# A change to a kernel

A Trainium2 kernel in raw Bass. Each change is traced through the code before it is run; then its result is given, and at the end why.

## The inputs

From the reference program:

~~~python
kernel_name = 'mk_gnn_preln_d4_gnn_r32_783b6a'
~~~

The reference program's inputs, by name, type and shape:

~~~text
x: float32 [3125, 160]
src: int32 [100000]
dst: int32 [100000]
edge_attr_10: float32 [100000, 10]
edge_attr_3: float32 [100000, 3]
edge_attr_4: float32 [100000, 4]
edge_attr_64: float32 [100000, 64]
edge_attr_8: float32 [100000, 8]
node_vec1: float32 [3125, 1]
L0_gnn_W_skip0: float32 [64, 96]
L0_gnn_W_skip1: float32 [32, 32]
L0_gnn_W_nl0: float32 [64, 64]
L0_gnn_W_nl1: float32 [32, 32]
L0_gnn_W_fc1: float32 [64, 64]
L0_gnn_W_fc2: float32 [64, 224]
L0_gnn_W_out_s: float32 [96, 96]
L0_gnn_W_out_v: float32 [128, 32]
L1_gnn_W_si0: float32 [64, 64]
L1_gnn_W_si1: float32 [32, 32]
L1_gnn_W_l1_0: float32 [64, 64]
L1_gnn_W_l1_1: float32 [32, 32]
L1_gnn_W_l2_00: float32 [64, 64]
L1_gnn_W_l2_10: float32 [32, 64]
L1_gnn_W_l2_01: float32 [64, 32]
L1_gnn_W_l2_11: float32 [32, 32]
L1_gnn_W_fc1: float32 [10, 100]
L1_gnn_W_fc2: float32 [100, 192]
L2_gnn_W1: float32 [64, 64]
L2_gnn_W2: float32 [32, 64]
L2_gnn_W3: float32 [64, 32]
L2_gnn_W4: float32 [32, 32]
L2_gnn_W5: float32 [32, 32]
L2_gnn_Ws: float32 [64, 64]
L2_gnn_Wv: float32 [32, 32]
L3_gnn_W_sc_s: float32 [64, 64]
L3_gnn_W_sc_v: float32 [32, 32]
L3_gnn_W1_s: float32 [64, 64]
L3_gnn_W1_v: float32 [32, 32]
L3_gnn_W2_s: float32 [96, 64]
L3_gnn_W2_v: float32 [96, 32]
L3_gnn_W3: float32 [96, 1]
L3_gnn_fcW1: float32 [8, 64]
L3_gnn_fcW2: float32 [64, 192]
~~~

## The kernel

This version passes the check below. Parts that the changes do not touch are left out, as marked.

~~~python
import math
from contextlib import ExitStack
import concourse.bass as bass
from concourse import mybir
F32 = mybir.dt.float32
I32 = mybir.dt.int32
I16 = mybir.dt.int16
BF16 = mybir.dt.bfloat16
ALU = mybir.AluOpType
ACT = mybir.ActivationFunctionType
AX_X = mybir.AxisListType.X
DVE, POOL, SP, ACTIVATION = mybir.EngineType.DVE, mybir.EngineType.Pool, mybir.EngineType.SP, mybir.EngineType.Activation
TENSOR = mybir.EngineType.PE
P = 128
NODES, EDGES = 3125, 100000
S0, V1 = 64, 32
NF = S0 + 3 * V1
BLOCKS = -(-NODES // P)
NPAD = BLOCKS * P
BIN = 32
BINS = NPAD // BIN
PAD_NODE = -(-NODES // BIN) * BIN
COLS = -(-EDGES // P)
GT = 8
FULL_BINS = PAD_NODE // BIN
MAX_TILES = (EDGES + FULL_BINS * (P - 1)) // P + 1
HALF = GT // 2
GROUPS = -(-MAX_TILES // GT)
TILES = GROUPS * GT
SLOTS = TILES * P
# ... lines 31 to 36 stand in the diff
RING = 2
PRODS = 4
A_EF, A_SH, A_IDX, A_KEY, A_W = 0, 64, 67, 68, 69
B_10, B_8, B_4, B_IDX, B_KEY, B_W = 0, 10, 18, 22, 23, 32
N_SCALED = 12 + 3
EPS = 1e-5
STORES = 5
assert BLOCKS % STORES == 0
ENDS = (0, 6, 12, 18, 22, BLOCKS)
# ... lines 46 to 57 stand in the diff
assert WORK >= 2 * PRODS * 416 + 2 * 512
PREP_FROM = SEGMENTS[2]
VEC_CUTS = (0, SEGMENTS[1] * CHUNK, COLS)
PAD_STEP = NODES // (P * GT)
COMPACT = (1, 2, 3)
RING_COLS = 2 * GT
RECORD = 4
LAG_FL = LAG_SC + 1
RECORDS = (GROUPS + 1) * PAIRS
TILE_MASK, COLUMN_MASK = 1023, 1023
assert TILES <= TILE_MASK and COLS <= COLUMN_MASK
HALVES = -(-COLS // HALF)
IN_FLIGHT = 3
LANES = 4
assert IN_FLIGHT < LANES and GT % LANES == 0 and HALF % LANES == 0
# ... lines 73 to 78 left out
        self.sem, self.base = sem, base
def wait(eng, signal, value):
    if is_static(value) and value <= 0:
        return
    if isinstance(signal, Signal):
        eng.wait_ge(signal.sem, value + signal.base)
    else:
        eng.wait_ge(signal, value)
def pipeline(eng, n, first, last, extra, body):
    for s in range(first):
        body(s, s // 2, s % 2)
    assert (n - first - last) % 2 == 0
    with eng.Fori(0, (n - first - last) // 2) as i:
        for u in range(first, first + 2):
            body(i * 2 + u, i + u // 2, u % 2)
    for s in range(n - last, n + extra):
        body(s, s // 2, s % 2)
def pairs(eng, a, b, body):
    assert a % 2 == 0 and b % 2 == 0
    with eng.Fori(0, (b - a) // 2) as i:
        for u in range(2):
            body(i * 2 + (a + u), i + a // 2, u)
# ... lines 101 to 176 left out
        return self.normed.get(step - lag, [])
def gnn_program(nc, t):
    ctx = ExitStack()
    with ctx:
        def sb(name, shape, dt=F32):
            return ctx.enter_context(nc.sbuf_tensor(name, shape, dt))
        def sem(name):
            return ctx.enter_context(nc.semaphore(name))
        rows_dram = [nc.dram_tensor("rows_a", (SLOTS, A_W), F32).ap(),
                     nc.dram_tensor("rows_b", (TCOLS * P * P, B_W), F32).ap()]
        given_dram = nc.dram_tensor("rows_given", (P * COLS + P, B_W), F32).ap()
# ... lines 188 to 193 stand in the diff
        x = sb("x", [P, BLOCKS * NF])
        attr = sb("attr", [P, BLOCKS])
        side = sb("side", [P, BLOCKS * 192])
        acc = sb("acc", [P, BINS * 256])
        ident = sb("ident", [P, P])
        iota_bin = sb("iota_bin", [P, BIN])
        iota_bins = sb("iota_bins", [P, BINS])
        tile_bins = sb("tile_bins_row", [1, LEAD + TCOLS * P], I32)
        w1 = {0: sb("w1_0", [P, P]), 1: sb("w1_1", [P, 4, 100]), 3: sb("w1_3", [P, 2, P])}
        w2 = {0: sb("w2_0", [P, 2, 224]), 1: sb("w2_1", [P, 192]), 3: sb("w2_3", [P, 2, 192])}
        wsum = {0: sb("wsum_0", [P, 2, 4, LAYERS[0].out])}
# ... lines 205 to 208 left out
        first_node = acc[:, BINS * LAYERS[1].width:BINS * LAYERS[1].width + TCOLS * P]
        fold_at = BINS * LAYERS[1].width + TCOLS * P
        turned_w = acc[:, fold_at:fold_at + 8 * 192].rearrange("p (i c r) -> p i c r", i=8, c=2)
        onehot_at = fold_at + 8 * 192
        assert tail >= onehot_at + 2 * GT * BIN
        onehot = [acc[:, onehot_at + GT * BIN * q:onehot_at + GT * BIN * (q + 1)].rearrange("p (t b) -> p t b", t=GT) for q in range(2)]
        guide_at = onehot_at + 2 * GT * BIN
        assert guide_at % (2 * GT) == 0
        guide = acc[0:1, guide_at:guide_at + RECORDS * RECORD].bitcast(I32)
        index_at = guide_at + RECORDS * RECORD
        index_cols = -(-COLS // RING_COLS) * RING_COLS
        index = acc[:, index_at:index_at + index_cols].bitcast(I32)
        assert tail >= index_at + index_cols and LEAD + TCOLS * P >= 2 * HALVES
# ... lines 222 to 228 left out
        gath_flat = gath_all[:, :, :].rearrange("p t c -> p (t c)")
# ... lines 230 to 244 left out
        index_r = [small[:, 10 + q, 0:RING_COLS].bitcast(I32) for q in range(2)]
        flat_keys, flat_index, turned_index = (side[:, TCOLS * P * i:TCOLS * P * (i + 1)] for i in range(3))
# ... lines 247 to 254 left out
        def weight_place(n, u, h):
            return weight_banks(n, u)[h], 224 * h if n == 1 else 0
        used = [0]
        def carve(words):
            a = used[0]
            used[0] += words
            assert used[0] <= BINS * 256
            return acc[:, a:a + words]
        even = COLS + COLS % 2
        stage = [[carve(CHUNK * w) for _ in range(2)] for w in (A_W, B_W)]
        pos_r = [carve(CHUNK).bitcast(I32) for _ in range(2)]
        blank = [carve(GT * w) for w in (A_W, B_W)]
# ... lines 267 to 272 stand in the diff
        key_next = carve(COLS).bitcast(I32)
        key_f = carve(COLS)
        int_a, int_b = carve(COLS).bitcast(I32), carve(COLS).bitcast(I32)
        bin_h = [carve(even // 2).bitcast(BF16)[:, 0:COLS] for _ in range(2)]
        sh = carve(3 * COLS)
        sh2 = carve(3 * COLS)
        norm = carve(COLS)
        pos_f = carve(COLS)
        tri, ones = carve(P), carve(P)
        tri_h = carve(P // 2).bitcast(BF16)
        one_at = carve(BINS).bitcast(BF16)[:, 0:2 * BINS - 1]
        ntile, first_tile, bins_f, pad, total_row = (carve(BINS) for _ in range(5))
        zero, total, tiles_of, first_slot = (carve(1) for _ in range(4))
        total_i = carve(1).bitcast(I32)
        base = [carve(COLS) for _ in range(2)]
        marks = [work[:, i * (even // 2):(i + 1) * (even // 2)].bitcast(BF16)[:, 0:COLS] for i in range(MARKS)]
        prefix = work[:, MARKS * (even // 2):MARKS * (even // 2) + COLS]
        assert MARKS * (even // 2) + COLS <= WORK
        by_tile = carve(TCOLS * BINS)
        falls = carve(1)
        tile_id, tile_bin, tile_pad, passed = (carve(TCOLS) for _ in range(4))
        tab = carve(TCOLS * 4).rearrange("p (c k) -> p c k", k=4)
        span, edge_i, some = carve(3), carve(3).bitcast(I32), carve(1)
        steps_of, advance = carve(2), carve(1)
        fours = carve(HALVES)
        rows_f, rows_i = carve(TCOLS * P), carve(TCOLS * P).bitcast(I32)
        release_row = carve(2 * HALVES).bitcast(I32)
        reached = [prefix[:, i * (HALVES // 2):(i + 1) * (HALVES // 2)].bitcast(BF16) for i in range(TCOLS)]
        assert HALVES % 2 == 0 and TCOLS * HALVES // 2 <= COLS
# ... lines 302 to 316 left out
        s_chain = sem("s_chain")
# ... lines 318 to 333 left out
        s_flat = sem("s_flat")
        s_turned = sem("s_turned")
        s_index = sem("s_index")
        s_indexd = sem("s_indexd")
        s_pos = [sem(f"s_pos{o}") for o in range(2)]
        s_falls = sem("s_falls")
        s_flag_sum = sem("s_flag_sum")
        s_flag = sem("s_flag")
        s_starts = sem("s_starts")
        s_nodes_of = sem("s_nodes_of")
        s_stage = [[sem(f"s_stage{o}{q}") for q in range(2)] for o in range(2)]
        s_fill = [sem(f"s_fill{o}") for o in range(2)]
# ... lines 346 to 352 stand in the diff
        def signals(names, n):
            return {k: Signal(sem(f"s_{k}_{n}"), 0) for k in names.split()}
        s_p = [signals("stat var root rstd h side ht hts m tab td0 td1", 0)] + [signals("", n) for n in (1, 2, 3)]
        s_e = [signals("rows0 rows1" + (" zero" if n else "") + (" tr tc m1 hid w prod" if n != 2 else ""), n) for n in range(4)]
        s_c = [signals({0: "t1 sig t2"}.get(n, ""), n) for n in range(4)]
        in_lane = [16 * len(range(j, COLS, LANES)) for j in range(LANES)]
        by_column = [s_e[n] for n in COMPACT]
        for names, where, each in (("bn mean h side", s_p[1:], BLOCKS), ("ht hts m tab", (s_p[1], s_p[3]), BLOCKS),
                                   ("oh", s_e, GROUPS), ("sel", s_e, 2 * GROUPS), ("key", s_e[1:], GROUPS), ("td", s_p[1:], 16 * STORES),
                                   ("gt0 gt1 gt2 gt3", s_e[0:1], 0), ("arrived_tiles", s_e[0:1], 0),
                                   ("gc0", by_column, in_lane[0]), ("gc1", by_column, in_lane[1]), ("gc2", by_column, in_lane[2]),
                                   ("gc3", by_column, in_lane[3]), ("arrived", by_column, COLS), ("copied", by_column, -(-COLS // RING_COLS)),
# ... lines 365 to 370 left out
        s_p[1]["guess"] = Signal(sem("s_guess"), 0)
        s_newton = sem("s_newton")
        for k, first in (("root", 2), ("rstd", 1)):
            shared = sem(f"s_{k}")
            for n in range(first, 4):
                s_p[n][k] = Signal(shared, sum(len(steps[i].batches) for i in range(first - 1, n - 1)))
# ... lines 377 to 386 left out
        for half in range(2):
# ... lines 388 to 416 left out
        def rows_a(q):
            flat = rows[q][:, :, :].rearrange("p t c -> p (t c)")
            return flat[:, 0:GT * 64], flat[:, GT * 64:GT * A_W].rearrange("p (t c) -> p t c", t=GT)
        def rows_b(q):
            return rows[q][:, :, :].rearrange("p t c -> p (t c)")[:, 0:GT * B_W]
        def scratch(i):
            return small[:, i, :]
        RSTD, NMR = 0, 1
        def xj(j, n=1):
            return x[:, bass.ds(j * NF, n * NF)]
        def sj(j):
# ... lines 428 to 442 stand in the diff
                skip_runtime_bounds_check_because="bins and columns of tiles")
            bins = [nc.s_assert_within(v, 0, BINS - 1, skip_runtime_bounds_check_because="bins") for v in record[0:2]]
            return bins + list(record[2:4])
        def ring_column(column):
            return gath_flat[:, bass.ds((column & (RING_COLS - 1)) * NF, NF)]
        block = ctx.enter_context(nc.Block())
        @block.sync
        def _(sp):
            sp.dma_start(key_i[0], t["skey"]).then_inc(s_src, 16)
            sp.dma_start(sh, t["edge_attr_3"]).then_inc(s_vec, 16)
            sp.dma_start(key_i[1], t["dkey"][0:P * COLS].rearrange("(p c) -> p c", p=P)).then_inc(s_dst, 16)
            sp.dma_start(key_next, t["dkey"][1:P * COLS + 1].rearrange("(p c) -> p c", p=P)).then_inc(s_dst, 16)
            def stage_rows(c, half, q):
                wait(sp, s_scat[q], half * (16 * CHUNK))
                sp.sem_inc(s_apart["sp"], 1)
                sp.dma_start(stage[0][q], t["rows_a"][:, bass.ds(c * (CHUNK * A_W), CHUNK * A_W)]).then_inc(s_stage[0][q], 16)
            def given(c, half, q):
                if within(c, CHUNKS):
                    wait(sp, s_given[q], half * 16)
                    sp.sem_inc(s_apart["sp"], 1)
                    sp.dma_start(stage[1][q], t["rows_b"][:, bass.ds(c * (CHUNK * B_W), CHUNK * B_W)]).then_inc(s_stage[1][q], 16)
                if within(c - 1, CHUNKS):
                    wait(sp, s_fill[1], c * 2)
                    sp.sem_inc(s_apart["sp"], 1)
                    sp.dma_start(given_dram[0:P * COLS, :].rearrange("(p c) w -> p (c w)", p=P)[:, bass.ds((c - 1) * (CHUNK * B_W), CHUNK * B_W)],
                                 stage[1][1 - q]).then_inc(s_given[1 - q], 16)
            for c in range(2):
                stage_rows(c, 0, c)
# ... lines 471 to 475 left out
            sp.dma_start(flat_keys[:, 0:whole].bitcast(I32).rearrange("p (b e) -> p b e", e=P),
                         skeys[0:whole, :].rearrange("(b p) e -> p b e", p=P)).then_inc(s_skeys, 16)
            sp.dma_start(flat_keys[0:COLS - whole, whole:whole + P].bitcast(I32), skeys[whole:COLS, :]).then_inc(s_skeys, 16)
            sp.wait_ge(s_init, 16)
            step = 0
            for c in range(2, SEGMENTS[1]):
                for _ in range(GIVEN_FIRST + 1 if c == 2 else GIVEN_EACH):
                    given(step, step // 2, step % 2)
                    step += 1
                stage_rows(c, c // 2, c % 2)
            for step in range(step, CHUNKS + 1):
                given(step, step // 2, step % 2)
            def tables(n, parts):
                S, m = s_p[n], BLOCKS // STORES
                for i in parts:
                    wait(sp, S["h"] if n == 2 else S["tab"], m * (i + 1))
                    sp.dma_start(table_dram[n].rearrange("(j p) c -> p j c", p=P)[:, m * i:m * (i + 1), :],
                                 table[:, m * i * NF:m * (i + 1) * NF].rearrange("p (j c) -> p j c", j=m)).then_inc(S["td"].sem, 16)
            def edge_rows(n):
                S, L = s_e[n], LAYERS[n]
                o, w = (0, A_W) if L.rowsA else (1, B_W)
                if n == 0:
                    for q in range(2):
                        sp.wait_ge(s_scat[q], 16 * CHUNK * (CHUNKS // 2))
                src = rows_dram[o].rearrange("(g p t) c -> p g (t c)", p=P, t=GT)
                def body(g, half, q):
                    if not L.compact:
                        wait(sp, S["arrived_tiles"], g * 2 - 2)
                        sp.sem_inc(s_apart["sp"], 1)
                    wait(sp, S["sel"], g * 2 - 2)
                    sp.sem_inc(s_apart["sp"], 1)
                    if L.mlp:
                        wait(sp, S["tr"], g - 1)
                    sp.sem_inc(s_apart["sp"], 1)
                    if L.rowsA:
                        one = src[:, bass.ds(g, 1), :].rearrange("p g (t c) -> p (g t) c", t=GT)
# ... lines 512 to 514 left out
                    else:
                        sp.dma_start(rows_b(q).unsqueeze(1), src[:, bass.ds(g, 1), :]).then_inc(S[f"rows{q}"].sem, 16)
# ... lines 517 to 526 left out
                    tables(n, range(STORES - 1, STORES))
                pairs(sp, 2, GROUPS, body)
            sp.wait_ge(s_out_rows, 2)
            records = guide_dram.rearrange("a (i r) -> a i r", r=RECORD)
            pairs_of = rows_i.rearrange("p (i h) -> p i h", h=2)
            with nc.allow_non_contiguous_dma(reason="a record per pair of tiles"):
                sp.dma_start(records[:, 0:LAG_FL, 0:2], pairs_of[2:3, 0:LAG_FL, :]).then_inc(s_written, 16)
                sp.dma_start(records[:, LAG_FL:, 0:2], pairs_of[2:3, 0:RECORDS - LAG_FL, :]).then_inc(s_written, 16)
                sp.dma_start(records[:, :, 2:4], pairs_of[3:4, 0:RECORDS, :]).then_inc(s_written, 16)
            sp.dma_start(first_node_dram.rearrange("(a c) -> a c", a=1), rows_f[1:2, :]).then_inc(s_written, 16)
            sp.dma_start(release_dram[:, :], release_row[0:1, :]).then_inc(s_written, 16)
            sp.wait_ge(s_starts, 1)
# ... lines 539 to 550 stand in the diff
            sp.dma_start(release, release_dram[:, :]).then_inc(s_nodes_of, 16)
            tables(1, range(STORES - 1))
            wait(sp, s_c[0]["trn"], BLOCKS)
            sp.dma_start(guide, guide_dram[:, :]).then_inc(s_nodes_of, 16)
            sp.wait_ge(s_placed, 1)
            sp.wait_ge(s_indexd, 16)
            sp.dma_start(index[:, 0:COLS], index_dram[:, :]).then_inc(s_nodes_of, 16)
            sp.dma_start(first_node, first_node_dram.rearrange("(a c) -> a c", a=1).to_broadcast([P, TCOLS * P])).then_inc(s_nodes_of, 16)
            sp.wait_ge(s_lz, 1)
            for dst, src in late:
                sp.dma_start(dst, src).then_inc(s_lw, 16)
            for n in range(1, 4):
# ... lines 563 to 574 left out
            for q in range(2):
                wait(sp, s_p[0][f"td{q}"], 16 * ((BLOCKS + 1 - q) // 2))
            for n in range(1, 4):
                wait(sp, s_p[n]["td"], 16 * STORES)
        @block.gpsimd
        def _(pool):
            for o, w in enumerate((A_W, B_W)):
                pool.memset(blank[o], 0.0).then_inc(s_blank, 1)
            pool.wait_ge(s_blank, 2)
            for o, (w, k) in enumerate(((A_W, A_KEY), (B_W, B_KEY))):
                pool.memset(blank[o].rearrange("p (t c) -> p t c", t=GT)[:, :, k:k + 1], -1.0).then_inc(s_blank, 1)
            for o, k in enumerate((A_IDX, B_IDX)):
                pool.iota(blank[o].rearrange("p (t c) -> p t c", t=GT)[:, :, k].bitcast(I32), pattern=[[PAD_STEP, GT]], base=0,
# ... lines 588 to 600 left out
            pool.iota(tile_id, pattern=[[P, TCOLS]], base=0, channel_multiplier=1,
# ... lines 602 to 604 left out
            pool.affine_select(out=ident[:, :], in_=ident[:, :], compare_op=ALU.not_equal, fill=1.0, base=0,
                               pattern=[[-1, P]], channel_multiplier=1)
            pool.affine_select(out=tri_h, in_=tri_h, compare_op=ALU.is_gt, fill=0.0, base=0,
                               pattern=[[1, P]], channel_multiplier=-1)
            pool.affine_select(out=tri, in_=tri, compare_op=ALU.is_gt, fill=0.0, base=0,
# ... lines 610 to 626 left out
                   (w2s[:, :], 1 / math.sqrt(96.0) / 8), (w2v[:, :], math.sqrt(3.0 / 128) / R3 / math.sqrt(32.0))]
            assert len(fac) + len(sum_factors(0)) == N_SCALED
            for i, (m, f) in enumerate(fac + sum_factors(0)):
                wait(pool, s_wf, i)
                pool.tensor_scalar(m, m, f, None, ALU.mult).then_inc(s_wf, 1)
            pool.wait_ge(s_wf, N_SCALED)
            pool.wait_ge(s_init, 16)
            def scatter(c, half, q):
                pool.wait_ge(s_fill[0], c * 4 + 4)
                pool.sem_inc(s_apart["pool"], 1)
                for u in range(CHUNK):
# ... lines 638 to 647 stand in the diff
                skip_runtime_bounds_check_because="a count of edges")
            with pool.If(flag != 0):
                pool.wait_ge(s_pos[1], 1)
                pool.wait_ge(s_indexd, 16)
                pool.dma_start(sorted_dram[P * COLS:, :], blank[1][:, 0:B_W]).then_inc(s_gd, 16)
                pool.wait_ge(s_gd, 16)
                with pool.Fori(0, CHUNKS) as c:
                    pool.dma_start(stage[1][0], given_dram[0:P * COLS, :].rearrange("(p c) w -> p (c w)", p=P)[:, bass.ds(c * (CHUNK * B_W), CHUNK * B_W)]).then_inc(s_gd, 16)
                    pool.tensor_copy(pos_r[0], pos_i[1][:, bass.ds(c * CHUNK, CHUNK)]).then_inc(s_gp, 1)
                    pool.wait_ge(s_gp, c + 1)
                    pool.sem_inc(s_apart["pool"], 1)
                    pool.wait_ge(s_gd, c * (16 + 16 * CHUNK) + 32)
                    pool.sem_inc(s_apart["pool"], 1)
                    for u in range(CHUNK):
                        pool.indirect_dma_start(
                            sorted_dram[:, :], bass.IndirectOffsetOnAxis(ap=pos_r[0][:, u:u + 1], axis=0),
                            stage[1][0][:, u * B_W:(u + 1) * B_W], None).then_inc(s_gd, 16)
                    pool.wait_ge(s_gd, c * (16 + 16 * CHUNK) + (32 + 16 * CHUNK))
                ordered = 16 + CHUNKS * (16 + 16 * CHUNK)
                with pool.Fori(0, CHUNKS) as c:
                    with nc.allow_non_contiguous_dma(reason="one word per edge"):
                        pool.dma_start(index_dram[:, bass.ds(c * CHUNK, CHUNK)].unsqueeze(2),
                                       sorted_dram[bass.ds(c * (CHUNK * P), CHUNK * P), B_IDX:B_IDX + 1].bitcast(I32)
# ... lines 671 to 673 left out
                ordered += 16 * CHUNKS
                with pool.Fori(0, TCOLS * P // GT) as c:
                    _, start = nc.values_load_multi_w_load_instructions(
                        starts_row[0:1, bass.ds(c * GT, GT)], engines=(POOL,),
                        min_val=0, max_val=P * COLS, skip_runtime_bounds_check_because="clamped to the number of edges")
                    for w in range(GT):
                        pool.dma_start(tiles_b[:, bass.ds(c, 1), w, :], sorted_dram[bass.ds(start[w], P), :].unsqueeze(1)).then_inc(s_gd, 16)
# ... lines 681 to 684 left out
            def newton(i):
                a, b = steps[0].batches[i]
                y, v, some = small[:, RSTD, a:b], small[:, 2, a:b], small[:, 3, a:b]
                wait(pool, s_p[1]["guess"], i + 1)
# ... lines 689 to 692 left out
                for _ in range(3):
# ... lines 694 to 698 left out
                pool.tensor_tensor(small[:, NMR, a:b], some, y, ALU.mult).then_inc(s_p[1]["rstd"].sem, 1)
            for n in range(4):
                L, S = LAYERS[n], s_e[n]
                if n:
# ... lines 703 to 714 left out
                    elif n == 2:
                        for j in range(BLOCKS):
                            if j and j % (BLOCKS // STORES) == 0:
                                cleared(j // (BLOCKS // STORES) - 1)
                            wait(pool, s_p[2]["h"], j + 1)
                            pool.tensor_tensor(xj(j), xj(j), table[:, j * NF:(j + 1) * NF], ALU.add).then_inc(s_p[2]["side"].sem, 1)
# ... lines 721 to 727 left out
                if n:
                    wait(pool, s_p[n]["td"], 16 * STORES)
                else:
                    for q in range(2):
                        wait(pool, s_p[n][f"td{q}"], 16 * ((BLOCKS + 1 - q) // 2))
# ... lines 733 to 741 left out
                def body(g, half, q, n=n, L=L, S=S):
                    wait(pool, S[f"rows{q}"], (half + 1) * (32 if n == 0 else 16))
                    first, w = (GT * 64 + A_IDX - A_SH, A_W - A_SH) if L.rowsA else (B_IDX, B_W)
                    flat = rows[q][:, :, :].rearrange("p t c -> p (t c)")
                    for u in range(GT):
# ... lines 747 to 750 left out
                        pool.indirect_dma_start(
                            gath[q][:, u, :], None, table_dram[n][:, :],
                            bass.IndirectOffsetOnAxis(ap=flat[:, u * w + first:u * w + first + 1].bitcast(I32), axis=0)).then_inc(S[f"gt{u % LANES}"].sem, 16)
# ... lines 754 to 763 left out
                def columns(r, half, q, n=n, S=S):
                    def copy(k, slot):
                        pool.tensor_copy(index_r[slot], index[:, bass.ds(k * RING_COLS, RING_COLS)]).then_inc(S["copied"].sem, 1)
# ... lines 767 to 769 left out
                    if not is_static(r) or r:
                        _, free = nc.values_load_multi_w_load_instructions(
                            release[0:1, bass.ds(r * 4 + ((HALVES if n == 2 else 0) - 4), 4)], engines=(POOL,), min_val=1, max_val=TILES,
                            skip_runtime_bounds_check_because="counts of tiles, one or more")
# ... lines 774 to 776 left out
                    for u in range(count):
# ... lines 778 to 784 left out
                        pool.indirect_dma_start(
                            gath_all[:, u, :], None, table_dram[n][:, :],
                            bass.IndirectOffsetOnAxis(ap=index_r[q][:, u:u + 1], axis=0)).then_inc(S[f"gc{u % LANES}"].sem, 16)
# ... lines 788 to 790 left out
                if not L.compact:
                    pipeline(pool, GROUPS, 2, 2, 0, body)
                else:
                    pool.wait_ge(s_nodes_of, 16 * NODE_LOADS)
                    pipeline(pool, -(-COLS // RING_COLS), 2, 1 if (-(-COLS // RING_COLS)) % 2 else 2, 0, columns)
            wait(pool, s_p[3]["side"], BLOCKS)
            for i in range(STORES - 1):
# ... lines 798 to 802 left out
                cosine, sine = (small[:, k, a:b].unsqueeze(2).to_broadcast([P, b - a, NF]) for k in (4, 5))
# ... lines 804 to 810 left out
        def _(act):
            act.wait_ge(s_blank, 6)
            act.dma_start(given_dram[P * COLS:, :], blank[1][:, 0:B_W]).then_inc(s_empty, 16)
            act.dma_start(rows_dram[0].rearrange("(g p t) c -> p g (t c)", p=P, t=GT),
                          blank[0].unsqueeze(1).to_broadcast([P, GROUPS, GT * A_W])).then_inc(s_init, 16)
# ... lines 816 to 820 left out
            def complete(c, half, q):
                wait(act, s_stage[1][q], half * 16 + 16)
                st = stage[1][q].rearrange("p (u c) -> p u c", c=B_W)
                at = bass.ds(c * CHUNK, CHUNK)
                act.activation(st[:, :, B_IDX:B_IDX + 1].bitcast(I32), key_i[0][:, at].unsqueeze(2),
                               ACT.Copy).then_inc(s_fill[1], 1)
                act.activation(st[:, :, B_KEY:B_KEY + 1], key_i[1][:, at].unsqueeze(2), ACT.Copy).then_inc(s_fill[1], 1)
            def prep_first():
                S = s_p[0]
# ... lines 830 to 832 left out
                def body(j, half, q):
                    if within(j, BLOCKS):
                        wait(act, S["ht"], j - 1)
                        act.activation(hbuf[q][:, :], xj(j), ACT.Relu, bias=small[:, NMR, bass.ds(j, 1)],
                                       scale=small[:, RSTD, bass.ds(j, 1)]).then_inc(S["h"].sem, 1)
                    if within(j - 2, BLOCKS):
                        wait(act, S["m"], j - 1)
                        wait(act, S[f"td{q}"], half * 16 - 16)
                        act.activation(trow[q][:, :], bank(6 + q, P, 0, NF), ACT.Copy).then_inc(S["tab"].sem, 1)
                        wait(act, S["tab"], j - 1)
                        act.dma_start(table_dram[0].rearrange("(j p) c -> p j c", p=P)[:, bass.ds(j - 2, 1), :],
                                      trow[q][:, :].unsqueeze(1)).then_inc(S[f"td{q}"].sem, 16)
                return body
            def fill(c, half, q):
                wait(act, s_stage[0][q], half * 16 + 16)
                st = stage[0][q].rearrange("p (u c) -> p u c", c=A_W)
                at = bass.ds(c * CHUNK, CHUNK)
                act.activation(st[:, :, A_SH:A_SH + 3],
                               sh[:, bass.ds(c * (3 * CHUNK), 3 * CHUNK)].rearrange("p (u c) -> p u c", c=3),
                               ACT.Copy).then_inc(s_fill[0], 1)
                act.activation(st[:, :, A_IDX:A_IDX + 1].bitcast(I32), key_i[1][:, at].unsqueeze(2),
                               ACT.Copy).then_inc(s_fill[0], 1)
                act.activation(st[:, :, A_KEY:A_KEY + 1], key_f[:, at].unsqueeze(2), ACT.Copy).then_inc(s_fill[0], 1)
                act.activation(pos_r[q], pos_i[0][:, at], ACT.Copy).then_inc(s_fill[0], 1)
            act.wait_ge(s_src, 16)
            act.wait_ge(s_dst, 32)
            act.wait_ge(s_pos[0], 1)
            done = 0
            for c in range(SEGMENTS[1]):
                fill(c, c // 2, c % 2)
                if c == 1:
                    roots(1)
                if c:
                    for _ in range(GIVEN_FIRST if c == 1 else GIVEN_EACH):
                        complete(done, done // 2, done % 2)
# ... lines 868 to 888 stand in the diff
                        prep_step(step + v, at, v)
            for c in range(PREP_FROM, PREP_FROM + 2):
                fill_and_prep(c, c // 2, c % 2)
            last = PREP_FROM + (BLOCKS - 1) // 2 // 2 * 2
# ... lines 893 to 901 stand in the diff
                hrows = 100 if n == 1 else P
                if n and L.mlp:
                    wait(act, s_p[n]["td"], 16 * STORES)
                def turned(g, S=S, tcols=tcols):
                    wait(act, S["tr"], g + 1)
                    act.activation(attrT[:, 0:tcols], bank(0, P, 0, tcols), ACT.Copy).then_inc(S["tc"].sem, 1)
                def hidden(g, q, n=n, S=S, hrows=hrows):
                    wait(act, S["m1"], g + 1)
                    if n == 0:
                        out, made = hid_t(0, q), bank(1, P, 0, 512)
                    else:
# ... lines 913 to 918 left out
                def select(g, h, q, n=n, L=L, S=S):
# ... lines 920 to 922 left out
                    for t in range(HALF * h, HALF * h + HALF):
                        if n == 0:
                            hot, e, kinds = sel[q][:, t, 0:BIN], rows_a(q)[1][:, t, 0:3], ((0, 128), (1, 160), (2, 192))
                        else:
                            hot, e = onehot[q][:, t, :], rows_b(q)[:, t * B_W + B_4:t * B_W + B_4 + 4]
# ... lines 928 to 940 left out
                pipeline(act, GROUPS, 2, 2, 0, body)
                T = s_p[n + 1] if n < 3 else None
# ... lines 943 to 985 left out
                def sines(i):
                    act.wait_ge(s_trig, 2 * i + 1)
                    part = slice(ENDS[i], ENDS[i + 1])
                    act.activation(scratch(4)[:, part], scratch(2)[:, part], ACT.Sin)
                    act.activation(scratch(5)[:, part], scratch(3)[:, part], ACT.Sin).then_inc(s_trig, 1)
# ... lines 991 to 1007 left out
        def _(dve):
# ... lines 1009 to 1014 left out
            def statistics():
                S = s_p[0]
                with dve.Fori(0, BLOCKS) as j:
                    dve.bn_stats(stats[:, bass.ds(j, 1), :].rearrange("p j c -> p (j c)"), xj(j)).then_inc(S["stat"].sem, 1)
# ... lines 1019 to 1031 left out
            def prep_first():
                S = s_p[0]
# ... lines 1034 to 1041 left out
                pipeline(dve, BLOCKS, 3, 2, 2, body)
# ... lines 1043 to 1049 left out
            def vectors(i, step):
# ... lines 1051 to 1060 left out
                elif step == 3:
                    link(dve.tensor_tensor(sh3[:, a:b, :], sh3[:, a:b, :], norm[:, a:b].unsqueeze(2).to_broadcast([P, b - a, 3]),
# ... lines 1063 to 1073 left out
            def bases(o):
# ... lines 1075 to 1101 left out
                cuts = (0, SEGMENTS[1] * CHUNK, BANK, COLS)
# ... lines 1103 to 1107 left out
            def tiles(o):
# ... lines 1109 to 1111 left out
                for c in range(TCOLS):
                    link(dve.tensor_scalar(bins_f, first_tile, tile_id[:, c:c + 1], 0.0, ALU.is_le, ALU.add,
                                           accum_out=tile_bin[:, c:c + 1]))
                if o == 0:
# ... lines 1116 to 1119 left out
                    link(dve.tensor_copy(tile_bins[0:1, LEAD + BANK:LEAD + TCOLS * P], bank(1, 1, 0, TCOLS * P - BANK)))
# ... lines 1121 to 1123 left out
                shape = [P, TCOLS, BINS]
                of_tile = by_tile.rearrange("p (c b) -> p c b", c=TCOLS)
                link(dve.tensor_tensor(first_tile, first_tile, ntile, ALU.add))
                link(dve.tensor_tensor(of_tile, first_tile.unsqueeze(1).to_broadcast(shape),
                                       tile_id.unsqueeze(2).to_broadcast(shape), ALU.is_le))
                link(dve.tensor_tensor(of_tile, of_tile, pad.unsqueeze(1).to_broadcast(shape), ALU.mult))
# ... lines 1130 to 1137 left out
                for c in range(TCOLS):
# ... lines 1139 to 1142 left out
                dve.tensor_copy(starts_row[0:1, BANK:TCOLS * P], bank(1, 1, 0, TCOLS * P - BANK)).then_inc(s_starts, 1)
                dve.tensor_copy(rows_f[0:4, 0:BANK], bank(0, 4, 0, BANK))
                dve.tensor_copy(rows_f[0:4, BANK:TCOLS * P], bank(1, 4, 0, TCOLS * P - BANK))
                dve.tensor_copy(rows_i[0:4, 0:BANK], bank(0, 4, 0, BANK))
                dve.tensor_copy(rows_i[0:4, BANK:TCOLS * P], bank(1, 4, 0, TCOLS * P - BANK)).then_inc(s_out_rows, 1)
# ... lines 1148 to 1151 left out
            def turn_keys():
                dve.wait_ge(s_skeys, 32)
                whole = COLS // P * P
                dve.tensor_copy(flat_index[:, 0:whole], flat_keys[:, 0:whole].bitcast(I32))
                dve.tensor_copy(flat_index[0:COLS - whole, whole:whole + P], flat_keys[0:COLS - whole, whole:whole + P].bitcast(I32)).then_inc(s_flat, 1)
                dve.wait_ge(s_turned, 1)
                dve.tensor_copy(turned_index[:, 0:BANK].bitcast(I32), bank(0, P, 0, BANK))
                dve.tensor_copy(turned_index[:, BANK:COLS].bitcast(I32), bank(1, P, 0, COLS - BANK)).then_inc(s_index, 1)
# ... lines 1160 to 1187 left out
            def segment(i):
                a, b = SEGMENTS[i] * CHUNK, SEGMENTS[i + 1] * CHUNK
# ... lines 1190 to 1215 left out
            prep_first()
            dve.wait_ge(s_fill[0], 4 * CHUNKS)
            dve.wait_ge(s_written, 16 * WRITTEN)
            link(dve.memset(acc[:, placing:], 0.0))
            for n in range(4):
                L, S, C = LAYERS[n], s_e[n], s_c[n]
                o = 0 if L.rowsA else 1
                if n:
                    wait(dve, S["zero"], 1)
                else:
                    dve.wait_ge(s_placed, 1)
# ... lines 1227 to 1232 stand in the diff
                if n == 2:
                    dve.wait_ge(s_lw, 16 * len(late))
                    for m, f in sum_factors(2):
                        ins = dve.tensor_scalar(m, m, f, None, ALU.mult)
                    ins.then_inc(s_lf, 1)
                    for i in range(4):
                        dve.wait_ge(s_fold, i + 1)
                        ins = dve.tensor_copy(turned_w[0:96, 2 * i:2 * i + 2, :, :],
                                              bank(i, 96, 0, 384).rearrange("p (i c r) -> p i c r", i=2, c=2))
                        ins.then_inc(s_lf, 1)
                    pack = wsum[2].rearrange("p c k o -> p (c k) o")
# ... lines 1244 to 1256 left out
                def select(g, half, q, n=n, L=L, S=S):
# ... lines 1258 to 1261 left out
                    else:
                        r = rows_b(q).rearrange("p (t c) -> p t c", c=B_W)
                        e0, e1 = r[:, :, B_4], r[:, :, B_4 + 1:B_4 + 4]
                        key = small[:, 7 + q, 0:GT]
                        dve.tensor_tensor(key, r[:, :, B_KEY], first_node[:, bass.ds(g * GT, GT)],
                                          ALU.subtract).then_inc(S["key"].sem, 1)
                        wait(dve, S["key"], g + 1)
                    nodes = iota_bin[:, :].unsqueeze(1).to_broadcast([P, GT, BIN])
# ... lines 1270 to 1275 left out
                    dve.tensor_tensor(hot, nodes, key.unsqueeze(2).to_broadcast([P, GT, BIN]),
                                      ALU.is_equal).then_inc(S["oh"].sem, 1)
                def flush(i, u, bins, n=n, L=L, S=S):
                    b = (u - L.lag_fl) % 2
                    wait(dve, S["sc"], i * 2 - (2 * L.lag_fl - 2))
                    for h in range(2):
                        wait(dve, S["fl"], i * 2 - (2 * L.lag_fl - h))
                        sums = acc[:, bass.ds(bins[h] * L.width, L.width)]
                        dve.tensor_tensor(sums, sums, bank(6 + b, P, 256 * h, 256 * h + L.width),
                                          ALU.add).then_inc(S["fl"].sem, 1)
                def products(i, g, u, half, q, record, n=n, L=L, S=S):
                    nv = (L.wcols - 128) // V1
                    if L.compact:
# ... lines 1289 to 1291 left out
                        for h in range(2):
# ... lines 1293 to 1295 left out
                            ps = bass.AP(work, at, [[WORK, P], [NF, 2], [1, S0]])
                            dve.tensor_tensor(ps, wt[:, 0:128].rearrange("p (w c) -> p w c", w=2),
                                              one[:, 0:S0].unsqueeze(1).to_broadcast([P, 2, S0]), ALU.mult)
                            pv = bass.AP(work, at + S0, [[WORK, P], [NF, nv], [V1, 3], [1, V1]])
                            ins = dve.tensor_tensor(pv, wt[:, 128:L.wcols].rearrange("p (w m) -> p w m", w=nv)
                                                    .unsqueeze(2).to_broadcast([P, nv, 3, V1]),
                                                    one[:, S0:NF].rearrange("p (c m) -> p c m", c=3)
                                                    .unsqueeze(1).to_broadcast([P, nv, 3, V1]), ALU.mult)
# ... lines 1304 to 1312 left out
                    ps = bass.AP(work, at, [[WORK, P], [L.row, 2], [352 if n == 0 else NF, 2], [1, S0]])
                    dve.tensor_tensor(ps, wt[:, :, 0:128].rearrange("p h (w c) -> p h w c", w=2),
                                      two[:, :, 0:S0].unsqueeze(2).to_broadcast([P, 2, 2, S0]), ALU.mult)
                    for h in range(2):
                        pv = bass.AP(work, at + L.row * h + S0, [[WORK, P], [96 if n == 0 else NF, nv], [V1, 3], [1, V1]])
                        ins = dve.tensor_tensor(pv, wt[:, h, 128:L.wcols].rearrange("p (w m) -> p w m", w=nv)
                                                .unsqueeze(2).to_broadcast([P, nv, 3, V1]),
                                                two[:, h, S0:NF].rearrange("p (c m) -> p c m", c=3)
                                                .unsqueeze(1).to_broadcast([P, nv, 3, V1]), ALU.mult)
                    ins.then_inc(S["prod"].sem, 1)
                def edges(g, half, q, n=n, L=L, o=o, select=select, flush=flush, products=products):
                    if n == 0:
                        _, bins = nc.values_load_multi_w_load_instructions(
                            tile_bins[0:1, bass.ds(g * GT + (LEAD - 2 * L.lag_fl), GT)], engines=(DVE,), min_val=0, max_val=BINS - 1,
                            skip_runtime_bounds_check_because="counts of at most BINS bins, less one")
# ... lines 1328 to 1340 left out
                pipeline(dve, GROUPS, 2, 2, 1, edges)
                T = s_p[n + 1] if n < 3 else None
                def turn_sums(j, n=n, L=L, C=C):
# ... lines 1344 to 1346 left out
                    if n % 2:
                        dve.tensor_copy(by_kind(sumT[q][0:96, 1, :])[:, 0], by_bin(bank(at, 96, 0, 512))[:, 0])
                        for i in range(3):
                            part = slice(V1 * i, V1 * i + V1)
                            ins = dve.tensor_copy(by_kind(sumT[q][part, 1, :])[:, 1], by_bin(pb[at][part, 0:512])[:, 1 + i])
# ... lines 1352 to 1377 left out
                def gated(j, C=C):
# ... lines 1379 to 1381 left out
                    dve.tensor_tensor(trow[q][:, 64:NF].rearrange("p (c m) -> p c m", c=3),
                                      tmp[q][:, 96:192].rearrange("p (c m) -> p c m", c=3),
                                      gate[q][:, 64:96].unsqueeze(1).to_broadcast([P, 3, V1]),
# ... lines 1385 to 1392 left out
                def guess(i, T=T):
                    a, b = steps[0].batches[i]
                    v, y = small[:, 2, a:b], small[:, RSTD, a:b].bitcast(I32)
                    wait(dve, T["mean"], b)
                    link(dve.tensor_scalar(v, moments[:, a:b, 1], EPS, None, ALU.add))
                    link(dve.tensor_scalar(y, v.bitcast(I32), 1, None, ALU.arith_shift_right))
# ... lines 1399 to 1430 left out
                def turned_out(i):
# ... lines 1432 to 1438 left out
                    link(dve.tensor_tensor(sc, sc, sine.unsqueeze(2).to_broadcast(shape), ALU.mult))
                    link(dve.tensor_tensor(xs, xs, sc, ALU.add))
                    link(dve.tensor_tensor(conv[:, :, 1:NF + 1], conv[:, :, 1:NF + 1],
                                           cosine.unsqueeze(2).to_broadcast(shape), ALU.mult))
# ... lines 1443 to 1445 left out
                if n == 2:
                    wait(dve, s_p[2]["side"], BLOCKS)
# ... lines 1448 to 1471 left out
        def _(pe):
            pe.wait_ge(s_const, 1)
            def prep_first():
                S = s_p[0]
# ... lines 1476 to 1495 left out
                pipeline(pe, BLOCKS, 3, 2, 1, body)
# ... lines 1497 to 1517 left out
            def rows_of_tiles(o):
                pe.wait_ge(s_tiletab, o + 1)
                count = 4 if o else 1
                for c in range(TCOLS):
# ... lines 1522 to 1524 left out
                if o:
                    for c in range(TCOLS):
                        ins = pe.matmul(bank(2, 1, 0, HALVES), one_at[:, BINS - 1:BINS], reached[c], start=c == 0, stop=c == TCOLS - 1)
                ins.then_inc(s_tilerows, 1)
            def turn_keys():
                pe.wait_ge(s_flat, 1)
                for c in range(TCOLS):
# ... lines 1532 to 1547 left out
            rank(0, 0, SEGMENTS[1] * CHUNK)
# ... lines 1549 to 1551 left out
            rank(0, SEGMENTS[1] * CHUNK, SEGMENTS[2] * CHUNK)
# ... lines 1553 to 1560 left out
            rank(0, SEGMENTS[2] * CHUNK, COLS)
# ... lines 1562 to 1569 left out
            for n in range(4):
# ... lines 1571 to 1573 left out
                if n != 2:
                    wait(pe, s_p[n]["side"], BLOCKS)
                    wait(pe, s_p[n]["tab"], BLOCKS)
# ... lines 1577 to 1665 left out
                def edges(g, half, q, n=n, L=L, S=S, turn=turn, hidden=hidden, weights=weights, sums=sums):
# ... lines 1667 to 1684 left out
                pipeline(pe, GROUPS, 2, 2, 1 if L.mlp else 0, edges)
# ... lines 1686 to 1691 left out
                T = s_p[n + 1] if n < 3 else None
# ... lines 1693 to 1740 left out
def kernel(**inputs):
# ... lines 1742 to 1747 left out
    def rows_of(parts, width):
        rows = np.concatenate([np.asarray(inputs[k]) for k in parts], axis=1)
# ... lines 1750 to 1753 left out
    arrays = {
# ... lines 1755 to 1760 left out
        "rows_b": rows_of(["edge_attr_10", "edge_attr_8", "edge_attr_4"], B_W),
# ... lines 1762 to 1765 left out
    t = {k: nc.dram_tensor(f"in_{k}", a.shape, mybir.dt.from_np(a.dtype), kind="ExternalInput").ap()
         for k, a in arrays.items()}
    t["out"] = nc.dram_tensor("out_x", (NPAD, NF), F32, kind="ExternalOutput").ap()
# ... lines 1769 to 1773 left out
~~~

## The check

Each version is built for the chip and then run in the instruction-level simulator with its race detector on. The run must end, and the outputs must be finite and agree with the reference within bounds. A version can fail by a data race, a semaphore race, a deadlock, NaN or inf, wrong values, a read of memory that it has not written, or a refusal by the build. The simulator fills memory that was never written with NaN and refuses most reads of bytes that still belong to an earlier tile.

## Change 1, to the kernel above

~~~diff
--- before.py
+++ after.py
@@ -31,6 +31,7 @@
 CHUNK = 23
 CHUNKS = COLS // CHUNK
 TCOLS = -(-TILES // P)
+B_WIDTH = 32
 PAIRS = GT // 2
 LAG_SC = 2
 LEAD = 6
@@ -46,12 +47,14 @@
 R2, R3 = math.sqrt(2.0), math.sqrt(3.0)
 assert COLS % CHUNK == 0 and CHUNKS % 2 == 0 and GROUPS % 2 == 0
 SEGMENTS = (0, 8, 18, CHUNKS)
-COPY_FROM = 6
-BEHIND = 2
+BLOCKS_FROM = 10
+BLOCK_LANES = 64
+BLOCK_STEPS = GT * (P // BLOCK_LANES)
 GIVEN_FIRST, GIVEN_EACH = 10, 4
-assert COPY_FROM + BEHIND == SEGMENTS[1] and GIVEN_FIRST + GIVEN_EACH * (SEGMENTS[1] - 2) == CHUNKS
-SPREAD = TCOLS * P // (CHUNKS - COPY_FROM)
-assert SPREAD * (CHUNKS - COPY_FROM) == TCOLS * P and SPREAD % (2 * GT) == 0
+assert BLOCKS_FROM >= SEGMENTS[1] + 2 and BLOCKS_FROM % 2 == 0 and BLOCKS_FROM + BLOCK_STEPS + 2 <= CHUNKS
+assert GIVEN_FIRST + GIVEN_EACH * (SEGMENTS[1] - 2) == CHUNKS
+ROW_GROUPS = TCOLS * P // GT
+assert BLOCK_LANES * B_WIDTH <= 2 * GT * NF
 MARKS, PREFIXES, AHEAD = 8, 4, 4
 BANK = 512
 WORK = 2 * PRODS * 320 + 2 * 1024
@@ -188,6 +191,7 @@
         sorted_dram = nc.dram_tensor("rows_sorted", (P * COLS + P, B_W), F32).ap()
         guide_dram = nc.dram_tensor("tile_guide", (1, RECORDS * RECORD), I32).ap()
         release_dram = nc.dram_tensor("release", (1, 2 * HALVES), I32).ap()
+        starts_dram = nc.dram_tensor("tile_starts", (1, TCOLS * P), I32).ap()
         index_dram = nc.dram_tensor("columns", (P, COLS), I32).ap()
         first_node_dram = nc.dram_tensor("tile_first_node", (TCOLS * P,), F32).ap()
         table_dram = [nc.dram_tensor(f"table_{n}", (NPAD, NF), F32).ap() for n in range(4)]
@@ -267,6 +271,7 @@
         pos_i = [None, carve(COLS).bitcast(I32)]
         unsorted = carve(1).bitcast(I32)
         starts_row = carve(TCOLS * P).bitcast(I32)
+        block_at = carve(GT).bitcast(I32)
         placing = used[0]
         pos_i[0] = carve(COLS).bitcast(I32)
         key_i = [carve(COLS).bitcast(I32) for _ in range(2)]
@@ -346,7 +351,9 @@
         s_given = [sem(f"s_given{q}") for q in range(2)]
         s_empty = sem("s_empty")
         s_scat = [sem(f"s_scat{q}") for q in range(2)]
-        s_copy = [sem("s_copy_sp"), sem("s_copy_act")]
+        s_blocks = sem("s_blocks")
+        s_block = sem("s_block")
+        s_copy = sem("s_copy")
         s_placed = sem("s_placed")
         s_gp = sem("s_gp")
         s_gd = sem("s_gd")
@@ -428,15 +435,8 @@
             return side[:, bass.ds(j * 192, 192)]
         skeys = t["skey"].rearrange("p c -> (p c)").rearrange("(c p) -> c p", p=P)
         tiles_b = rows_dram[1].rearrange("(g p t) c -> p g t c", p=P, t=GT)
-        def copy_tiles(eng, kind, part, c):
-            for v in range(0, SPREAD // 2, GT):
-                u = part * (SPREAD // 2) + v
-                _, start = nc.values_load_multi_w_load_instructions(
-                    starts_row[0:1, bass.ds((c - COPY_FROM) * SPREAD + u, GT)], engines=(kind,),
-                    min_val=0, max_val=P * COLS, skip_runtime_bounds_check_because="clamped to the number of edges")
-                for w in range(GT):
-                    eng.dma_start(tiles_b[:, bass.ds((c - COPY_FROM) * (SPREAD // GT) + u // GT, 1), w, :],
-                                  given_dram[bass.ds(start[w], P), :].unsqueeze(1)).then_inc(s_copy[part], 16)
+        def block_buffer():
+            return gath_flat[0:ROW_GROUPS, 0:BLOCK_LANES * B_W]
         def pair_record(kind, i):
             _, record = nc.values_load_multi_w_load_instructions(
                 guide[0:1, bass.ds(i * RECORD, RECORD)], engines=(kind,), min_val=0, max_val=COLS - 1,
@@ -539,12 +539,18 @@
             for q in range(2):
                 sp.wait_ge(s_given[q], 16 * (CHUNKS // 2))
             sp.wait_ge(s_empty, 16)
-            def rows_and_tiles(c, half, q):
-                stage_rows(c, half, q)
-                copy_tiles(sp, SP, 0, c - BEHIND)
-            pairs(sp, SEGMENTS[1], CHUNKS, rows_and_tiles)
-            for c in range(CHUNKS - BEHIND, CHUNKS):
-                copy_tiles(sp, SP, 0, c)
+            sp.dma_start(starts_dram[:, :], starts_row[0:1, :]).then_inc(s_blocks, 16)
+            sp.wait_ge(s_blocks, 16)
+            sp.dma_start(block_at[0:ROW_GROUPS, :], starts_dram.rearrange("a (g t) -> (a g) t", t=GT)).then_inc(s_blocks, 16)
+            def store_block(i):
+                t, lane = i // 2, BLOCK_LANES * (i % 2)
+                sp.wait_ge(s_block, 16 * (i + 1))
+                sp.dma_start(tiles_b[lane:lane + BLOCK_LANES, :, t, :].rearrange("l g c -> g l c"),
+                             block_buffer().rearrange("g (l c) -> g l c", c=B_W)).then_inc(s_copy, 16)
+            for c in range(SEGMENTS[1], CHUNKS):
+                stage_rows(c, c // 2, c % 2)
+                if 0 <= c - 2 - BLOCKS_FROM < BLOCK_STEPS:
+                    store_block(c - 2 - BLOCKS_FROM)
             edge_rows(0)
             wait(sp, s_e[0]["fl"], TILES)
             sp.wait_ge(s_written, 16 * WRITTEN)
@@ -638,10 +644,27 @@
                     pool.indirect_dma_start(
                         rows_dram[0][:, :], bass.IndirectOffsetOnAxis(ap=pos_r[q][:, u:u + 1], axis=0),
                         stage[0][q][:, u * A_W:(u + 1) * A_W], None).then_inc(s_scat[q], 16)
-            pipeline(pool, CHUNKS, 2, 0, 0, scatter)
+            def gather_block(i):
+                t, lane = i // 2, BLOCK_LANES * (i % 2)
+                if i == 0:
+                    pool.wait_ge(s_blocks, 32)
+                    pool.wait_ge(s_empty, 16)
+                    for q in range(2):
+                        pool.wait_ge(s_given[q], 16 * (CHUNKS // 2))
+                wait(pool, s_copy, 16 * i)
+                pool.indirect_dma_start(block_buffer(), None, given_dram[:, :],
+                                        bass.IndirectOffsetOnAxis(ap=block_at[0:ROW_GROUPS, t:t + 1], axis=0),
+                                        element_offset=lane * B_W).then_inc(s_block, 16)
+            for c in range(2):
+                scatter(c, 0, c)
+            pairs(pool, 2, BLOCKS_FROM, scatter)
+            for c in range(BLOCKS_FROM, CHUNKS):
+                scatter(c, c // 2, c % 2)
+                if c - BLOCKS_FROM < BLOCK_STEPS:
+                    gather_block(c - BLOCKS_FROM)
             for q in range(2):
                 pool.wait_ge(s_scat[q], 16 * CHUNK * (CHUNKS // 2))
-                pool.wait_ge(s_copy[q], 16 * TCOLS * P // 2)
+            pool.wait_ge(s_copy, 16 * BLOCK_STEPS)
             pool.wait_ge(s_flag, 1)
             _, (flag,) = nc.values_load_multi_w_load_instructions(
                 unsorted[0:1, 0:1], engines=(POOL,), min_val=0, max_val=P * COLS,
@@ -868,21 +891,14 @@
                         done += 1
             assert done == CHUNKS
             act.wait_ge(s_pos[0], 2)
-            act.wait_ge(s_empty, 16)
-            for q in range(2):
-                act.wait_ge(s_given[q], 16 * (CHUNKS // 2))
-            act.wait_ge(s_starts, 1)
-            def fill_and_copy(c, half, q):
-                fill(c, half, q)
-                copy_tiles(act, ACTIVATION, 1, c - BEHIND)
-            pairs(act, SEGMENTS[1], SEGMENTS[2], fill_and_copy)
+            pairs(act, SEGMENTS[1], SEGMENTS[2], fill)
             act.wait_ge(s_pos[0], 3)
             act.wait_ge(s_nodes, 32)
             act.wait_ge(s_index, 1)
             act.dma_start(index_dram[:, :], turned_index[:, 0:COLS].bitcast(I32)).then_inc(s_indexd, 16)
             prep_step = prep_first()
             def fill_and_prep(c, half, q):
-                fill_and_copy(c, half, q)
+                fill(c, half, q)
                 step, at = (c - PREP_FROM) * 2, (c - PREP_FROM)
                 for v in range(2):
                     if not is_static(c) or step + v < BLOCKS + 2:
@@ -893,9 +909,7 @@
             pairs(act, PREP_FROM + 2, last, fill_and_prep)
             for c in range(last, last + 2):
                 fill_and_prep(c, c // 2, c % 2)
-            pairs(act, last + 2, CHUNKS, fill_and_copy)
-            for c in range(CHUNKS - BEHIND, CHUNKS):
-                copy_tiles(act, ACTIVATION, 1, c)
+            pairs(act, last + 2, CHUNKS, fill)
             for n in range(4):
                 L, S, C = LAYERS[n], s_e[n], s_c[n]
                 tcols = 512 if n == 0 else 256
@@ -1227,6 +1241,8 @@
                     link(dve.memset(acc[:, 0:placing], 0.0))
                 if n != 2:
                     for q in range(2):
+                        if n == 0:
+                            wait(dve, s_p[0][f"td{q}"], 16 * ((BLOCKS + 1 - q) // 2))
                         link(dve.memset(sel[q][:, :, 32:128], 0.0))
                 if n:
                     dve.wait_ge(s_nodes_of, 16 * NODE_LOADS)
~~~

### Trace

1. The diff in order.
 - Constants: B_WIDTH=32, BLOCKS_FROM=10, BLOCK_LANES=64, BLOCK_STEPS, ROW_GROUPS. COPY_FROM, BEHIND and SPREAD go.
 - New DRAM tensor `starts_dram` (1, TCOLS*P).
 - `block_at` is carved from acc before `placing`.
 - `s_copy` becomes one semaphore, and `s_blocks` and `s_block` are new.
 - `copy_tiles` is replaced by `block_buffer()` in `gath_flat`.
 - SP stores starts, reloads them as `block_at`, and runs `store_block`.
 - Pool runs `gather_block` between scatters and waits on `s_copy`.
 - ACT loses its copies and its waits on `s_empty`, `s_given` and `s_starts`.
 - DVE gains waits on `td0`/`td1` before clearing `sel[q]` in layer 0.

2. Numbers. COLS=782 and CHUNKS=34. MAX_TILES=879, so GROUPS=110, TILES=880, TCOLS=7 and TCOLS*P=896. ROW_GROUPS=896/8=112 and BLOCK_STEPS=8*2=16. The asserts read 10>=10, 10 even, 28<=34, 10+4*6=34, and 64*32=2048<=2*8*160=2560. B_W is 32, equal to B_WIDTH. All hold.

3. Does `block_at` overflow acc? The printed carves add up as follows: stage 3174+1472, pos_r 46, blank 808, pos_i[1] 782, one word, starts_row 896, block_at 8, giving placing=7187. The printed carves after it reach 25335 words against 25600 (265 words, 1060 bytes, left). Lines 302 to 316 are unseen and may carve more, but the growth is only 8 words (32 bytes).

4. Who writes `block_at` before it is read? SP passes `sp.wait_ge(s_starts, 1)`, stores starts_row (1x896) and waits 16. It then loads `starts_dram` as [112,8] into `block_at[0:112]`, reaching 32. Pool holds at `pool.wait_ge(s_blocks, 32)`. The write-then-read through DRAM is ordered by the full completion count, which the Trainium skill's DMA page requires rather than queue order. Entry [g,t] is start[8g+t].

5. Do the gather and store give the old contents? Before, `tiles_b[:, g, w, :]` received given rows start[8g+w]..+127. Now step i has t=i//2 and lane=0 or 64. Partition g receives 2048 words from row start+lane, that is, 64 rows of 32. The store's destination `tiles_b[lane:lane+64, :, t, :]` has shape [64,112,32], turned to [112,64,32]; the source is [112,(64 32)], also [112,64,32]. i=0 covers t=0 lanes 0..63, i=7 covers t=3 lanes 64..127, i=15 covers t=7 lanes 64..127. Every cell is covered once.

6. Out of bounds? Starts are clamped to at most 100096. Lane 64 then ends at row 100096+127=100223, and given_dram has 100224 rows. The last 128 rows are filled by ACT under `s_empty`, and Pool waits 16 there plus 16*17 on each `s_given`. All rows read have been written.

7. Is the gather legal? It is issued from Pool, into SBUF, with a [112,1] index. The destination run of 2048 words is wider than the 32-word source row, and `element_offset` is a new argument here. If the row coefficient is the source width (32), the address is 32*start+32*lane, as wanted. The Trainium skill does not say whether the builder demands equal widths, so some doubt stays. The store's SBUF side steps partitions in dim 0 only. It has 112*64=7168 runs, 448 per engine at k=16, far under 65,535.

8. Can gather i+1 overwrite the buffer under store i? Gather i waits `s_copy` 16*i, which is full completion of stores 0..i-1. Store i waits `s_block` 16*(i+1). Only one transfer is in flight on each semaphore, so 16, 128 (i=7) and 256 (i=15) each mean exactly one set of increments; no intermediate count is mixed.

9. Deadlock? At SP c=12: `stage_rows(12)` needs scatter 10 to finish, then store 0 needs gather 0, which Pool issues after scatter 10. Scatter 10 needs fill 10, hence stage 10, issued at c=10. Gather 1 (after scatter 11) needs store 0, already due at c=12, and scatter 11 needs stage 11, issued earlier. Middle: store 8 at c=20 needs gather 8 after scatter 18; gather 8 needs store 7 at c=19. Last: store 15 at c=27 needs gather 15 after scatter 25. No cycle forms, and scatters 26..33 drain normally.

10. Do Pool's scatter trips change? `pairs(pool, 2, 10, scatter)` passes c=2..9 with half=c//2 and q=c%2, and the static tail does likewise. stage_rows gets the same triples for c=8..33. The local `t` in the two block functions shadows the input dict only inside them, where no input is used.

11. ACT's removed waits. Could fill(8) now run too early? It waits `s_stage[0][0]`, incremented by an SP DMA issued after SP's waits on `s_starts`, `s_given` and `s_empty`. The order survives transitively. The remaining fills and prep retain `s_pos[0]` 2 and 3.

12. What did ACT's old `s_copy[1]` increments also cover? They followed the final `trow` stores on ACT's queue, and Pool waited for them before placement ended. Removing them could expose `sel` to a clear while those stores read. DVE now waits td0>=16*13 and td1>=16*12: blocks 0..24 split 13 even and 12 odd, matching the stores. Whether each `trow[q]` lies in the same-numbered `sel[q]` is in unprinted lines.

13. Is the buffer itself free? Gathers run at Pool steps 10..25 while ACT prep starts at 18, using hbuf and trow. The lines that lay out `gath_all` and those buffers are left out, so aliasing there cannot be shown. Layer 0's own gathers into `gath[q]` follow `pool.wait_ge(s_copy, 16 * BLOCK_STEPS)` on Pool, after the last store has read the buffer.

14. End of life. DVE clears acc[0:placing], with starts_row and block_at, only after `s_placed`. Pool waits on `s_copy` 256 before its unsorted-flag test; the lines that raise `s_placed` are not printed. By 256, all gathers have read block_at and SP's reload has finished. The other clear, acc[placing:], begins above block_at. The fallback branch rewrites `tiles_b` only after `s_copy` 256, and its starts_row loads follow s_starts through the same chain.

15. Weighing. No printed line yields a fault. The riskiest access is the reuse of `gath_flat`, closed in its own rotation by `wait(pool, s_copy, 16 * i)` and at hand-over by the 256 wait. Remaining risk is hidden aliasing, which would race, then the wide gather with `element_offset`, which the build might refuse. The forecast is a pass.

Verdict before the run: it passes the check (chance of passing: 69 in 100).

### Result

The version passed the check. It also gave the right result on a Trainium2 chip.

## Why change 1 passed

A near version failed with a data race:

~~~text
RaceCondition: Single-core race (core 0)
WRITE(sel_0) without proper synchronization with prior op READ(sel_0) that updates s_td0_0 to 208, but this WRITE only waited on s_td0_0 >= 192. The prior op is SDMA packets on HWDGE queue of Activation (qActDynamicHW) engines 0,1,2,3,4,5,6,7,8,9,10,11,12,13,14,15 (#27 on engine 0).
Prior Instruction I-6205 : ACT DMACopy wait:S[s_tab_0]>=25 out=[dt.float32@table_0_set+491520:[[160, 128], [1, 160]]] in=[dt.float32@sel_0_set+352:[[1792, 128], [1, 160]]] queue=qActDynamicHW mode=Copy oob_is_err=True cce_op=AluOpType.bypass single_packet=False ant_dge_precooked=True  update:S[s_td0_0]+=16
[cut]
~~~

From that version to this one:

~~~diff
--- before.py
+++ after.py
@@ -1242,4 +1242,6 @@
                 if n != 2:
                     for q in range(2):
+                        if n == 0:
+                            wait(dve, s_p[0][f"td{q}"], 16 * ((BLOCKS + 1 - q) // 2))
                         link(dve.memset(sel[q][:, :, 32:128], 0.0))
                 if n:
~~~

The easiest break is DVE's layer-0 `dve.memset(sel[q][:, :, 32:128], 0.0)` against ACT's last `trow[q]` stores, which read the `sel` buffers. The near version's message names that pair: READ of sel_0 by the ACT store to table_0 at 491520 = 24·128·160 (block 24), raising `s_td0_0` to 208. DVE's write was ordered only by 192.

That 192 likely arrives through ACT: for the same block, `wait(act, S[f"td{q}"], half * 16 - 16)` gives 13·16−16 with half = 13. It covers the twelve earlier even stores, not the thirteenth.

The lines that differ add `wait(dve, s_p[0][f"td{q}"], 16 * ((BLOCKS + 1 - q) // 2))`: 208 for q=0 (13 stores) and 192 for q=1 (12 stores). The message shows only sel_0; a race for q=1 is not shown.

Before change 1, ACT's later `copy_tiles` transfers incremented `s_copy[1]`, and Pool waited for them. That likely ordered the earlier stores on the same queue.

The deciding rule is that an engine may overwrite a DMA's source only once it is ordered after that DMA's completion, as by a wait for its full count. The message enforces it, and the DMA page says only the full increment means the data has landed.

The trace in hindsight. The forecast was right. Step 12 decided it: removing ACT's copies took away the order on the `trow` stores, and the new DVE waits at 13 and 12 stores restore it.



Steps 12 and 13 rested on left-out lines. The message settles step 12's open layout for q=0 (the store reads `sel_0_set+352`). The pass settles, for the build and simulator, step 7's doubt on the wide gather with `element_offset` and step 13's aliasing doubt. The chip run also gave the right result. Step 15 names `gath_flat` as the riskiest access, whereas the near version broke at `sel`.

To carry over. When a change removes DMAs whose completion others waited for, check which earlier transfers on that queue those waits also covered, and that any buffer they read is overwritten only behind something that still proves them complete, such as a wait for their own full count, last transfer included.
